# A change to a kernel

A Trainium2 kernel in raw Bass. Each change is traced through the code before it is run; then its result is given, and at the end why.

## The inputs

From the reference program:

~~~python
kernel_name = 'mk_recurrent_d1_jaxref_r8_78caa7'
~~~

The reference program's inputs, by name, type and shape:

~~~text
L0_attn_hidden_states: float32 [2, 1024, 512]
L0_attn_in_proj_w: float32 [10304, 512]
L0_attn_conv_weight: float32 [6144, 4]
L0_attn_conv_bias: float32 [6144]
L0_attn_dt_bias: float32 [64]
L0_attn_A_log: float32 [64]
L0_attn_D: float32 [64]
L0_attn_norm_weight: float32 [4096]
L0_attn_out_proj_w: float32 [512, 4096]
L0_ffn_lora_A: float32 [8, 16, 512]
L0_ffn_lora_B: float32 [8, 512, 16]
L0_ffn_W: float32 [512, 512]
L0_ffn_bias: float32 [512]
L0_ffn_lora_weights: float32 [8]
~~~

## The kernel

This version passes the check below.

~~~python
from contextlib import ExitStack
import concourse.bass as bass
from concourse import mybir
F32 = mybir.dt.float32
F32R = mybir.dt.float32r
ALU = mybir.AluOpType
ACT = mybir.ActivationFunctionType
P = 128
BATCH, SEQ, DM = 2, 1024, 512
HEADS, HD, NS, GROUPS, TAPS = 64, 64, 128, 8, 4
INNER = HEADS * HD
GC = INNER // GROUPS
GH = HEADS // GROUPS
CONV = INNER + 2 * GROUPS * NS
PROJ = INNER + CONV + HEADS
KT = DM // P
XT = GC // P
MT = XT + 2
BLK = 512
NCH = SEQ // P
CPB = BLK // P
NBLK = SEQ // BLK
LORA_N, LORA_R = 8, 16
LORA_SCALE = 32 / 16
EPS = 1e-5
A_LOG_MAX = 88.7
EXP_ZERO = -200.0
class Mark:
    def __init__(self, sem):
        self.sem, self.n = sem, 0
class Slot:
    def __init__(self, buf, mark=None):
        self.buf, self.mark, self.free = buf, mark, []
class Ring:
    def __init__(self, slots):
        self.slots, self.at = slots, -1
    def take(self):
        self.at = (self.at + 1) % len(self.slots)
        return self.slots[self.at]
class Queues:
    def __init__(self):
        self.steps = {k: [] for k in ("tensor", "vector", "scalar", "gpsimd", "sync")}
        self.seen = {k: {} for k in self.steps}
    def do(self, engine, step, after=(), mark=None, by=1):
        for m, n in after:
            if self.seen[engine].get(m, 0) < n:
                self.seen[engine][m] = n
                self.steps[engine].append(lambda e, m=m, n=n: e.wait_ge(m.sem, n))
        if mark is None:
            self.steps[engine].append(step)
            return None
        mark.n += by
        self.steps[engine].append(lambda e: step(e).then_inc(mark.sem, by))
        return mark, mark.n
    def wait(self, engine, after):
        self.do(engine, lambda e: None, after)
    def play(self, engine, e):
        for step in self.steps[engine]:
            step(e)
def build(nc, hidden, w_in_t, conv_w, conv_b, dt_bias, a_log, d_skip, norm_w, w_out_t,
          lora_a, lora_b_t, w_ffn_t, ffn_bias, lora_w, out):
    ctx = ExitStack()
    with ctx:
        def sb(name, shape, dt=F32):
            return ctx.enter_context(nc.sbuf_tensor(name, shape, dt))
        def mark(name):
            return Mark(ctx.enter_context(nc.semaphore(name)))
        def dma_slots(name, shape, n):
            return [Slot(sb(f"{name}{i}", shape), mark(f"landed_{name}{i}")) for i in range(n)]
        q = Queues()
        do = q.do
        decays_d = nc.dram_tensor("decays_d", [BATCH, NCH, HEADS, P], F32).ap()
        totals_d = nc.dram_tensor("totals_d", [BATCH, NCH, HEADS], F32).ap()
        prefix_d = nc.dram_tensor("prefix_d", [P, NCH, P], F32).ap()
        ffn_d = nc.dram_tensor("ffn_d", [BATCH, NCH, P, DM], F32).ap()
        xn_hi = sb("xn_hi", [P, KT, SEQ], F32R)
        xn_lo = sb("xn_lo", [P, KT, SEQ], F32R)
        out_sum = sb("out_sum", [P, NCH, DM])
        wconv_hi = sb("wconv_hi", [P, KT, MT * P], F32R)
        wconv_lo = sb("wconv_lo", [P, KT, MT * P], F32R)
        wgate_hi = sb("wgate_hi", [P, KT, GC], F32R)
        wgate_lo = sb("wgate_lo", [P, KT, GC], F32R)
        wout_hi = sb("wout_hi", [P, XT, DM], F32R)
        wout_lo = sb("wout_lo", [P, XT, DM], F32R)
        stage = Ring(dma_slots("stage", [P, KT * GC], 2))
        xc = Ring([Slot(sb(f"xc{i}", [P, MT, BLK])) for i in range(2)])
        halo = Ring([Slot(sb(f"halo{i}", [P, TAPS - 1 + BLK])) for i in range(3)])
        tails = sb("tails", [P, MT, TAPS - 1])
        decay = Ring(dma_slots("decay", [P, GH * P], 3))
        x_tok = Slot(sb("x_tok", [P, GC]))
        dtx = Ring([Slot(sb(f"dtx{i}", [P, GC])) for i in range(2)])
        skip = Slot(sb("skip", [P, GC]))
        xw = Ring([Slot(sb(f"xw{i}", [P, GC])) for i in range(2)])
        b_tok = Ring([Slot(sb(f"b_tok{i}", [P, NS])) for i in range(2)])
        y = Slot(sb("y", [P, GC]))
        sgate = Slot(sb("sgate", [P, GC]))
        yn = Ring([Slot(sb(f"yn{i}", [P, GC])) for i in range(2)])
        ynt_hi = Slot(sb("ynt_hi", [P, XT, P], F32R))
        ynt_lo = Slot(sb("ynt_lo", [P, XT, P], F32R))
        state = Ring([Slot(sb(f"state{i}", [NS, GC])) for i in range(2)])
        prefix_dt = Slot(sb("prefix_dt", [P, NCH, P]))
        total_bc = Slot(sb("total_bc", [P, NCH * HEADS]))
        prefix_marks = [mark(f"landed_prefix{c}") for c in range(NCH)]
        io = Slot(sb("io", [P, DM]), mark("landed_io"))
        next_x = Slot(sb("next_x", [P, DM])[:, :], mark("landed_next_x"))
        eye8 = sb("eye8", [P, GH, P])
        convw_sb = sb("convw_sb", [P, CONV // P, TAPS])
        convb_sb = sb("convb_sb", [P, CONV // P])
        normw_sb = sb("normw_sb", [P, INNER // P])
        skip_bc = sb("skip_bc", [P, HEADS])
        dtb_sb = sb("dtb_sb", [P, 1])
        nega_sb = sb("nega_sb", [P, 1])
        loraw_sb = sb("loraw_sb", [P, 1])
        half = sb("half", [P, 1])
        stats = sb("stats", [P, NCH, 6])
        mean_var = sb("mean_var", [P, NCH, 2])
        rstd = sb("rstd", [P, NCH])
        square_sum = sb("square_sum", [P, 1])
        mean_square = sb("mean_square", [P, 1])
        rstd_col = sb("rstd_col", [P, 1])
        eye = eye8[:, 0, :]
        def bank(name):
            return ctx.enter_context(nc.psum_tensor(name, [P, 512], F32))
        big = Ring([Slot(bank(f"big{i}")) for i in range(2)])
        turned = Ring([Slot(bank(f"turned{i}")) for i in range(2)])
        ps_g = Slot(bank("ps_g"))
        ps_u = Slot(bank("ps_u"))
        ps_in = Slot(bank("ps_in"))
        ps_cs = Slot(bank("ps_cs"))
        names = """par eye half nega loraw stat mv var rstd norm turn_x hi lo loraB wffn mm_ffn
            ffn_wh ffn_wl ffn_lo biased ffn_act ffn_st mm_dt z absz e u negc lnu ru cru dt da dstart dcopy dz
            pfx st_pfx tot mm_pt pt mm_conv h_full h_head h_tail tap0 taps silu
            w_hi w_lo w_lo_dve wout_scaled mm_t mm_bt mm_g xt bt dtx skip scan M xw mm_cs mm_in mm_u mm_gate cs
            y1 y2 sdec state ssq var2 rstd2 sgate yn mm_ynt hi2 lo2 mm_out osum fin1 fin2 fin3
            stored""".split()
        k = {n: mark("s_" + n) for n in names}
        def three_passes(psum, pairs, after, done):
            n = len(pairs) * 3
            i = 0
            for a_hi, a_lo, b_hi, b_lo in pairs:
                for a, b in ((a_hi, b_hi), (a_hi, b_lo), (a_lo, b_hi)):
                    i += 1
                    tok = do("tensor", lambda e, a=a, b=b, i=i: e.matmul(
                        psum, a, b, start=(i == 1), stop=(i == n)),
                        after if i == 1 else (), done if i == n else None)
            return tok
        small = [(convw_sb[:, :, :], conv_w),
                 (convb_sb[:, :], conv_b),
                 (normw_sb[:, :], norm_w),
                 (skip_bc[:, :], d_skip.partition_broadcast(P)),
                 (dtb_sb[0:HEADS, :], dt_bias), (dtb_sb[HEADS:P, :], dt_bias),
                 (nega_sb[0:HEADS, :], a_log), (nega_sb[HEADS:P, :], a_log),
                 (loraw_sb[:, :], lora_w)]
        for dst, src in small:
            params = do("scalar", lambda e, dst=dst, src=src: e.dma_start(dst, src), (), k["par"], 16)
        zeroed = do("gpsimd", lambda e: e.memset(eye8[:, :, :], 0.0), (), k["eye"])
        eye_ready = do("gpsimd", lambda e: e.affine_select(
            out=eye8[:, :, :], in_=eye8[:, :, :], compare_op=ALU.not_equal, fill=1.0, base=0,
            pattern=[[0, GH], [-1, P]], channel_multiplier=1), [zeroed], k["eye"])
        half_ready = do("gpsimd", lambda e: e.memset(half[:, :], -0.5), (), k["half"])
        t = do("vector", lambda e: e.tensor_scalar(nega_sb[:, :], nega_sb[:, :], A_LOG_MAX, None, ALU.min),
               [params], k["nega"])
        t = do("scalar", lambda e: e.activation(nega_sb[:, :], nega_sb[:, :], ACT.Exp), [t], k["nega"])
        nega_ready = do("vector", lambda e: e.tensor_scalar(nega_sb[:, :], nega_sb[:, :], -1.0, None, ALU.mult),
                        [t], k["nega"])
        loraw_ready = do("vector", lambda e: e.tensor_scalar(loraw_sb[:, :], loraw_sb[:, :], LORA_SCALE, None,
                                                             ALU.mult), [params], k["loraw"])
        w_free = {"conv_x": [], "conv_bc": [], "gate": [], "out": []}
        w_ready = {}
        def in_cols(a, n):
            return w_in_t[:, a:a + n].rearrange("(t p) c -> p t c", p=P)
        def weight(kind, g):
            if kind == "conv_x":
                return [(0, in_cols(INNER + g * GC, GC))], wconv_hi[:, :, 0:GC], wconv_lo[:, :, 0:GC]
            if kind == "conv_bc":
                return ([(i * NS, in_cols(2 * INNER + (i * GROUPS + g) * NS, NS)) for i in range(2)],
                        wconv_hi[:, :, GC:MT * P], wconv_lo[:, :, GC:MT * P])
            if kind == "gate":
                return [(0, in_cols(g * GC, GC))], wgate_hi[:, :, :], wgate_lo[:, :, :]
            if kind == "out":
                return ([(0, w_out_t[g * GC:(g + 1) * GC, :].rearrange("(t p) c -> p t c", p=P))],
                        wout_hi[:, :, :], wout_lo[:, :, :])
            return ([(i * HEADS, in_cols(INNER + CONV, HEADS)) for i in range(2)],
                    wout_hi[:, :, 0:P], wout_lo[:, :, 0:P])
        fetched = {}
        def fetch_weight(kind, g, room=None):
            room = room or stage.take()
            pieces, hi, lo = weight(kind, g)
            cols = sum(src.shape[2] for _, src in pieces)
            raw = room.buf[:, 0:KT * cols].rearrange("p (t c) -> p t c", t=KT)
            for at, src in pieces:
                landed = do("sync", lambda e, at=at, src=src: e.dma_start(raw[:, :, at:at + src.shape[2]], src),
                            room.free, room.mark, 16)
            fetched[kind] = raw, hi, lo, landed, g, room
        def scale_out_weight():
            raw, hi, lo, landed, g, room = fetched["out"]
            for t in range(XT):
                scaled = do("scalar", lambda e, t=t: e.activation(
                    raw[:, t, :], raw[:, t, :], ACT.Copy, scale=normw_sb[:, g * XT + t:g * XT + t + 1]),
                    [landed, params], k["wout_scaled"])
            fetched["out"] = raw, hi, lo, scaled, g, room
        def split_weight(kind, tiles=range(KT), lo_engines=("gpsimd",) * KT):
            raw, hi, lo, landed, g, room = fetched[kind]
            ready = [landed] + w_free["out" if kind == "dt" else kind]
            done = {}
            for t in tiles:
                h = do("scalar", lambda e, t=t: e.activation(hi[:, t, :], raw[:, t, :], ACT.Copy),
                       ready, k["w_hi"])
                eng = lo_engines[t]
                done[eng] = do(eng, lambda e, t=t: e.tensor_tensor(
                    lo[:, t, :], raw[:, t, :], hi[:, t, :].bitcast(F32), ALU.subtract),
                    ready + [h], k["w_lo" if eng == "gpsimd" else "w_lo_dve"])
            room.free = w_ready[kind] = [h] + list(done.values())
        xn_ready = [None] * NCH
        xn_read = [[] for _ in range(NCH)]
        norm_used = [[] for _ in range(NCH)]
        def norm_fetch(b, c, tile):
            tile.landed = do("sync", lambda e: e.dma_start(tile.buf, hidden[b, c * P:(c + 1) * P, :]),
                             tile.free, tile.mark, 16)
        def norm_stats(c, tile):
            t = do("vector", lambda e: e.bn_stats(stats[:, c, :], tile.buf), [tile.landed], k["stat"])
            t = do("vector", lambda e: e.bn_aggr(mean_var[:, c, :], stats[:, c, :]), [t] + norm_used[c], k["mv"])
            t = do("gpsimd", lambda e: e.tensor_scalar(rstd[:, c:c + 1], mean_var[:, c, 1:2], EPS, None, ALU.add),
                   [t], k["var"])
            tile.rstd = do("gpsimd", lambda e: e.tensor_tensor(
                rstd[:, c:c + 1], rstd[:, c:c + 1], half[:, :], ALU.pow), [t, half_ready], k["rstd"])
        def norm_apply(c, tile):
            tile.normed = do("vector", lambda e: e.tensor_scalar(
                tile.buf, tile.buf, mean_var[:, c, 0:1], rstd[:, c:c + 1], ALU.subtract, ALU.mult),
                [tile.rstd], k["norm"])
            norm_used[c] = [tile.normed]
        def norm_turn(c, tile):
            ps = turned.take()
            for t in range(KT):
                tr = do("tensor", lambda e, t=t: e.transpose(
                    ps.buf[:, t * P:(t + 1) * P], tile.buf[:, t * P:(t + 1) * P], eye),
                    [tile.normed, eye_ready] + ps.free, k["turn_x"] if t == KT - 1 else None)
            tile.free = [tr]
            cols = slice(c * P, (c + 1) * P)
            src = ps.buf[:, :].rearrange("p (t c) -> p t c", t=KT)
            tile.hi = do("scalar", lambda e: e.activation(xn_hi[:, :, cols], src, ACT.Copy), [tr] + xn_read[c],
                         k["hi"])
            tile.turned, ps.free = ps, [tile.hi]
        def norm_split(c, tile):
            h, ps = tile.hi, tile.turned
            cols = slice(c * P, (c + 1) * P)
            src = ps.buf[:, :].rearrange("p (t c) -> p t c", t=KT)
            l = do("vector", lambda e: e.tensor_tensor(
                xn_lo[:, :, cols], src, xn_hi[:, :, cols].bitcast(F32), ALU.subtract), [h] + xn_read[c], k["lo"])
            ps.free = [l]
            xn_ready[c] = [h, l]
        small_rooms = [[(decay.slots[i], at) for i in (1, 2) for at in (0, BLK)],
                       [(s, 0) for s in yn.slots + state.slots]]
        def step_sizes(b, j):
            zs, es, us, ds = (s.buf[:, at:at + BLK] for s, at in small_rooms[j])
            free = [m for s, _ in small_rooms[j] for m in s.free]
            hi, lo = wout_hi, wout_lo
            cols = slice(j * BLK, (j + 1) * BLK)
            ps = big.take()
            mm = three_passes(ps.buf[:, :], [(hi[:, t, 0:P], lo[:, t, 0:P], xn_hi[:, t, cols],
                                              xn_lo[:, t, cols]) for t in range(KT)],
                              w_ready["dt"] + block_ready(j) + ps.free, k["mm_dt"])
            z = do("scalar", lambda e, ps=ps, cols=cols: e.activation(
                zs, ps.buf[:, :], ACT.Identity, bias=dtb_sb[:, 0:1]), [mm, params] + free, k["z"])
            ps.free = [z]
            for c in range(j * CPB, (j + 1) * CPB):
                xn_read[c] = [mm]
            w_free["out"] = [mm]
            t = do("vector", lambda e: e.scalar_tensor_tensor(es, zs, -1.0, zs, ALU.mult, ALU.min),
                   [z] + free, k["absz"])
            t = do("scalar", lambda e: e.activation(es, es, ACT.Exp), [t], k["e"])
            yield
            u = do("vector", lambda e: e.tensor_scalar(us, es, 1.0, None, ALU.add), [t] + free, k["u"])
            t = do("vector", lambda e: e.scalar_tensor_tensor(es, us, -1.0, es, ALU.add, ALU.subtract),
                   [u], k["negc"])
            ln = do("scalar", lambda e: e.activation(ds, us, ACT.Ln), [u] + free, k["lnu"])
            ru = do("scalar", lambda e: e.activation(us, ds, ACT.Exp, scale=-1.0), [ln, t], k["ru"])
            yield
            t = do("vector", lambda e: e.tensor_tensor(es, es, us, ALU.mult), [ru], k["cru"])
            t = do("vector", lambda e: e.tensor_tensor(ds, ds, es, ALU.subtract), [t, ln], k["dt"])
            dt = do("vector", lambda e: e.scalar_tensor_tensor(ds, zs, 0.0, ds, ALU.max, ALU.add), [t], k["dt"])
            t = do("vector", lambda e: e.tensor_scalar(us, ds, nega_sb[:, 0:1], EXP_ZERO,
                                                       ALU.mult, ALU.max), [dt, nega_ready], k["da"])
            da = do("scalar", lambda e: e.activation(us, us, ACT.Exp), [t], k["da"])
            yield
            heads = slice(0, HEADS)
            starts = lambda buf: buf.rearrange("p (c i) -> p c i", i=P)[heads, :, 0:1]
            t1 = do("gpsimd", lambda e: e.memset(zs, 0.0), [dt], k["dstart"])
            t0 = do("vector", lambda e: e.tensor_copy(es, us), [da], k["dz"])
            dz = do("vector", lambda e: e.memset(starts(es), 0.0), [t0], k["dz"])
            d1 = do("vector", lambda e: e.tensor_copy(starts(zs), starts(us)), [t1, da], k["dcopy"])
            pfx = do("vector", lambda e: e.tensor_tensor_scan(ds[heads, :], es[heads, :], zs[heads, :], 0.0,
                                                              ALU.mult, ALU.add), [dz, d1, da], k["pfx"])
            first = j * CPB
            std = do("sync", lambda e: e.dma_start(
                decays_d[b, first:first + CPB].rearrange("c h i -> h c i"),
                es[heads, :].rearrange("h (c i) -> h c i", i=P)), [dz], decays_marks[b][j], 16)
            yield
            ps = ps_u
            for i in range(CPB):
                mm = do("tensor", lambda e, i=i, ps=ps: e.transpose(
                    ps.buf[:, i * P:(i + 1) * P], ds[:, i * P:(i + 1) * P], eye),
                    [pfx] + ps.free, k["mm_pt"] if i == CPB - 1 else None)
            cp = do("scalar", lambda e, ps=ps: e.activation(
                prefix_dt.buf[:, first:first + CPB, :], ps.buf[:, :].rearrange("p (c i) -> p c i", i=P),
                ACT.Copy), [mm] + prefix_free[j], k["pt"])
            ps.free = [cp]
            stt = do("sync", lambda e: e.dma_start(totals_d[b:b + 1, first:first + CPB],
                                                   prefix_dt.buf[P - 1:P, first:first + CPB, 0:HEADS]),
                     [cp], totals_marks[b][j], 16)
            if b > 0:
                stp = do("sync", lambda e: e.dma_start(prefix_d[:, first:first + CPB, :],
                                                       prefix_dt.buf[:, first:first + CPB, :]), [cp],
                         prefix_stored[j], 16)
                prefix_free[j] = [stt, stp]
            else:
                loaded = do("sync", lambda e: e.dma_start(
                    total_bc.buf[:, first * HEADS:(first + CPB) * HEADS],
                    totals_d[b, first:first + CPB].rearrange("c h -> (c h)").partition_broadcast(P)),
                    [stt], totals_loaded[j], 16)
                prefix_ready[0][first:first + CPB] = [[cp, loaded]] * CPB
            for s, _ in small_rooms[j]:
                s.free = [mm, std, d1]
            decays_stored[b][j] = [std]
        decays_stored = [[None] * NBLK for _ in range(BATCH)]
        prefix_ready = [[None] * NCH for _ in range(BATCH)]
        prefix_free = [[] for _ in range(NBLK)]
        decays_marks = [[mark(f"st_decays{b}{j}") for j in range(NBLK)] for b in range(BATCH)]
        totals_marks = [[mark(f"st_totals{b}{j}") for j in range(NBLK)] for b in range(BATCH)]
        prefix_stored = [mark(f"st_prefix{j}") for j in range(NBLK)]
        totals_loaded = [mark(f"landed_totals{j}") for j in range(NBLK)]
        def block_ready(j):
            return [m for c in range(j * CPB, (j + 1) * CPB) for m in xn_ready[c]]
        def reload_prefix(c):
            m = prefix_marks[c]
            hs = slice(c * HEADS, (c + 1) * HEADS)
            used = [(k[n], k[n].n) for n in ("cs", "dtx", "sdec")]
            do("sync", lambda e: e.dma_start(prefix_dt.buf[:, c, :], prefix_d[:, c, :]),
               used + [(prefix_stored[c // CPB], 16)], m, 16)
            t = do("sync", lambda e: e.dma_start(total_bc.buf[:, hs], totals_d[1, c].partition_broadcast(P)),
                   used + [(totals_marks[1][c // CPB], 16)], m, 16)
            prefix_ready[1][c] = [t]
        scratch = xc.slots[1].buf[:, :, :].rearrange("p m c -> p (m c)")
        lora_a_sb, lora_b_sb, lora_bs_sb, bias_sb = (scratch[:, i * DM:(i + 1) * DM] for i in range(4))
        room = xc.slots[0].buf[:, :, :].rearrange("p m c -> p (m c)")
        ffn_room = Slot(room[:, 0:KT * DM], mark("landed_ffn"))
        dt_room = Slot(room[:, KT * DM:KT * (DM + P)], mark("landed_dt"))
        def ffn_weights_fetch():
            for dst, src in ((lora_a_sb, lora_a), (lora_b_sb, lora_b_t), (bias_sb, ffn_bias.partition_broadcast(P))):
                got = do("sync", lambda e, dst=dst, src=src: e.dma_start(dst, src), (), k["wffn"], 16)
            raw = ffn_room.buf.rearrange("p (t c) -> p t c", t=KT)
            landed = do("sync", lambda e: e.dma_start(raw, w_ffn_t.rearrange("(t p) c -> p t c", p=P)),
                        (), ffn_room.mark, 16)
            return got, raw, landed
        def ffn_merge(got, raw, landed):
            scaled = do("vector", lambda e: e.tensor_scalar(lora_bs_sb, lora_b_sb, loraw_sb[:, 0:1], None,
                                                            ALU.mult), [got, loraw_ready], k["loraB"])
            for t in range(KT):
                ps = big.take()
                mm = do("tensor", lambda e, t=t, ps=ps: e.matmul(
                    ps.buf[:, :], lora_a_sb[:, t * P:(t + 1) * P], lora_bs_sb, start=True, stop=True),
                    [scaled, got] + ps.free, k["mm_ffn"])
                w = do("vector", lambda e, t=t, ps=ps: e.tensor_tensor(
                    raw[:, t, :], raw[:, t, :], ps.buf[:, :], ALU.add), [mm, landed], k["ffn_wl"])
                ps.free = [w]
                h = do("scalar", lambda e, t=t: e.activation(wgate_hi[:, t, :], raw[:, t, :], ACT.Copy),
                       [w], k["ffn_wh"])
                l = do("gpsimd", lambda e, t=t: e.tensor_tensor(
                    wgate_lo[:, t, :], raw[:, t, :], wgate_hi[:, t, :].bitcast(F32), ALU.subtract),
                    [w, h], k["ffn_lo"])
            xc.slots[0].free = [h, l]
            w_ready["ffn"] = [h, l, got]
        ffn_out = Ring([sgate, x_tok])
        ffn_banks = Ring([ps_in, ps_cs])
        ffn_stored = [mark("ffn_stored0"), mark("ffn_stored1")]
        def ffn_chunk(b, c):
            cols = slice(c * P, (c + 1) * P)
            ps = ffn_banks.take()
            mm = three_passes(ps.buf[:, :], [(xn_hi[:, t, cols], xn_lo[:, t, cols], wgate_hi[:, t, :],
                                              wgate_lo[:, t, :]) for t in range(KT)],
                              w_ready["ffn"] + xn_ready[c] + ps.free, k["mm_ffn"])
            xn_read[c] = [mm]
            w_free["gate"] = [mm]
            return ps, mm
        def ffn_finish(b, c, ps, mm):
            bd = do("vector", lambda e: e.tensor_tensor(y.buf[:, :], ps.buf[:, :], bias_sb, ALU.add),
                    [mm] + y.free, k["biased"])
            ps.free = [bd]
            o = ffn_out.take()
            a = do("scalar", lambda e: e.activation(o.buf[:, :], y.buf[:, :], ACT.Silu), [bd] + o.free, k["ffn_act"])
            y.free = [a]
            o.free = [do("sync", lambda e: e.dma_start(ffn_d[b, c], o.buf[:, :]), [a], ffn_stored[c % 2], 16)]
            xc.slots[1].free = [bd]
        tail_ready = [None] * MT
        pending_taps = []
        def finish_taps(keep=0):
            while len(pending_taps) > keep:
                pending_taps.pop(0)()
        def conv_tile(g, blk, m, slot, ready):
            tile = g * XT + m if m < XT else INNER // P + (m - XT) * GROUPS + g
            cols = slice(blk * BLK, (blk + 1) * BLK)
            mc = slice(m * P, (m + 1) * P)
            ps = big.take()
            mm = three_passes(ps.buf[:, :], [(wconv_hi[:, t, mc], wconv_lo[:, t, mc], xn_hi[:, t, cols],
                                              xn_lo[:, t, cols]) for t in range(KT)],
                              w_ready["conv_x" if m < XT else "conv_bc"] + block_ready(blk) + ps.free, k["mm_conv"])
            h = halo.take()
            hb, acc = h.buf, slot.buf[:, m, :]
            full = do("scalar", lambda e: e.activation(hb[:, TAPS - 1:], ps.buf[:, :], ACT.Copy),
                      [mm] + h.free, k["h_full"])
            t0 = do("scalar", lambda e: e.activation(
                acc, ps.buf[:, :], ACT.Identity, bias=convb_sb[:, tile:tile + 1],
                scale=convw_sb[:, tile, TAPS - 1:TAPS]), [params] + slot.free, k["tap0"])
            ps.free = [t0, full]
            if blk == 0:
                head = do("gpsimd", lambda e: e.memset(hb[:, 0:TAPS - 1], 0.0), h.free, k["h_head"])
            else:
                head = do("gpsimd", lambda e: e.tensor_copy(hb[:, 0:TAPS - 1], tails[:, m, :]),
                          h.free + [tail_ready[m]], k["h_head"])
            h.free = []
            if blk < NBLK - 1:
                tail_ready[m] = do("gpsimd", lambda e: e.tensor_copy(tails[:, m, :], hb[:, BLK:]),
                                   [full, head], k["h_tail"])
                h.free = [tail_ready[m]]
            def taps():
                tok = t0
                for i in range(TAPS - 1):
                    tok = do("vector", lambda e, i=i: e.scalar_tensor_tensor(
                        acc, hb[:, i:i + BLK], convw_sb[:, tile, i:i + 1], acc, ALU.mult, ALU.add),
                        [tok, full, head], k["taps"])
                h.free = h.free + [tok]
                ready[m] = do("scalar", lambda e: e.activation(acc, acc, ACT.Silu), [tok], k["silu"])
            pending_taps.append(taps)
            return mm
        def heads_bc(ap, n=HD):
            return ap.unsqueeze(2).to_broadcast([P, GH, n])
        def by_head(ap):
            return ap.rearrange("p (h c) -> p h c", h=GH)
        def fetch_decays(ch):
            b, g, c = ch["b"], ch["g"], ch["c"]
            d = ch["decay"] = decay.take()
            src = decays_d[b, c, g * GH:(g + 1) * GH, :].rearrange("h i -> (h i)").partition_broadcast(P)
            ch["landed"] = do("sync", lambda e: e.dma_start(d.buf[:, :], src),
                              d.free + decays_stored[b][c // CPB], d.mark, 16)
        def load_stage(ch):
            g, c, slot, ready = ch["g"], ch["c"], ch["slot"], ch["ready"]
            cc = slice((c % CPB) * P, (c % CPB + 1) * P)
            ps = turned.take()
            for m in range(XT):
                tr = do("tensor", lambda e, m=m: e.transpose(
                    ps.buf[:, m * P:(m + 1) * P], slot.buf[:, m, cc], eye),
                    [ready[m], eye_ready] + ps.free, k["mm_t"] if m == XT - 1 else None)
            xt = do("scalar", lambda e: e.activation(x_tok.buf[:, :], ps.buf[:, :], ACT.Copy),
                    [tr] + x_tok.free, k["xt"])
            ps.free = [xt]
            dt_cols = prefix_dt.buf[:, c, HEADS + g * GH:HEADS + (g + 1) * GH]
            dx = ch["dtx"] = dtx.take()
            ch["dtx_t"] = do("vector", lambda e: e.tensor_tensor(
                by_head(dx.buf[:, :]), by_head(x_tok.buf[:, :]), heads_bc(dt_cols), ALU.mult),
                [xt] + prefix_ready[ch["b"]][c] + dx.free, k["dtx"])
            ch["xt"] = xt
            d = ch["decay"]
            sc = do("vector", lambda e: e.tensor_tensor_scan(
                d.buf[:, :], d.buf[:, :], eye8[:, :, :].rearrange("p h i -> p (h i)"), 0.0,
                ALU.mult, ALU.add), [ch["landed"], eye_ready], k["scan"])
            if c < NCH - 1:
                w = ch["xw"] = xw.take()
                ch["xw_t"] = do("vector", lambda e: e.tensor_tensor(
                    by_head(w.buf[:, :]), by_head(dx.buf[:, :]),
                    by_head(d.buf[:, :])[:, :, P - 1:P].to_broadcast([P, GH, HD]), ALU.mult),
                    [ch["dtx_t"], sc] + w.free, k["xw"])
            ch["scan"] = sc
        def mask_stage(ch):
            c, slot, ready = ch["c"], ch["slot"], ch["ready"]
            cc = slice((c % CPB) * P, (c % CPB + 1) * P)
            if c < NCH - 1:
                bt = do("tensor", lambda e: e.transpose(ps_u.buf[:, 0:P], slot.buf[:, XT, cc], eye),
                        [ready[XT]] + ps_u.free, k["mm_bt"])
                b_ = ch["b_tok"] = b_tok.take()
                ch["bt"] = do("scalar", lambda e: e.activation(b_.buf[:, :], ps_u.buf[:, 0:P], ACT.Copy),
                              [bt] + b_.free, k["bt"])
                ps_u.free = [ch["bt"]]
            gm = do("tensor", lambda e: e.matmul(ps_g.buf[:, 0:P], slot.buf[:, XT, cc], slot.buf[:, XT + 1, cc],
                                                 start=True, stop=True),
                    [ready[XT], ready[XT + 1]] + ps_g.free, k["mm_g"])
            ch["gm"] = gm
        def product_stage(ch):
            d = ch["decay"]
            ch["M_t"] = do("vector", lambda e: e.tensor_tensor(
                by_head(d.buf[:, :]), by_head(d.buf[:, :]),
                ps_g.buf[:, 0:P].unsqueeze(1).to_broadcast([P, GH, P]), ALU.mult),
                [ch["scan"], ch["gm"]] + ([ch["xw_t"]] if ch["c"] < NCH - 1 else []), k["M"])
            ps_g.free = [ch["M_t"]]
        def skip_stage(ch):
            g = ch["g"]
            ch["skip_t"] = do("gpsimd", lambda e: e.tensor_tensor(
                by_head(skip.buf[:, :]), by_head(x_tok.buf[:, :]),
                heads_bc(skip_bc[:, g * GH:(g + 1) * GH]), ALU.mult), [ch["xt"], params] + skip.free, k["skip"])
            x_tok.free = [ch["dtx_t"], ch["skip_t"]]
        def gate_stage(ch):
            c = ch["c"]
            cols = slice(c * P, (c + 1) * P)
            ps = big.take()
            mm = three_passes(ps.buf[:, :], [(xn_hi[:, t, cols], xn_lo[:, t, cols], wgate_hi[:, t, :],
                                              wgate_lo[:, t, :]) for t in range(KT)],
                              w_ready["gate"] + xn_ready[c] + ps.free, k["mm_gate"])
            w_free["gate"] = [mm]
            xn_read[c] = [mm, last_conv[c // CPB]]
            ch["sgate_t"] = do("scalar", lambda e: e.activation(sgate.buf[:, :], ps.buf[:, :], ACT.Silu),
                               [mm] + sgate.free, k["sgate"])
            ps.free = [ch["sgate_t"]]
        def mix_stage(ch):
            g, c, slot = ch["g"], ch["c"], ch["slot"]
            cc = slice((c % CPB) * P, (c % CPB + 1) * P)
            dx, mx = ch["dtx"], ch["decay"]
            tok = None
            if c > 0:
                s = ch["state_in"]
                tok = do("tensor", lambda e: e.matmul(ps_cs.buf[:, :], slot.buf[:, XT + 1, cc], s.buf[:, :],
                                                      start=True, stop=True),
                         [ch["state_t"]] + ps_cs.free, k["mm_cs"])
            for h in range(GH):
                n = 2 * HD if h < GH - 1 else HD
                mi = do("tensor", lambda e, h=h, n=n: e.matmul(
                    ps_in.buf[:, h * HD:h * HD + n], mx.buf[:, h * P:(h + 1) * P],
                    dx.buf[:, h * HD:h * HD + n], start=True, stop=True, skip_group_check=True),
                    [ch["M_t"], ch["dtx_t"]] + ps_in.free, k["mm_in"] if h == GH - 1 else None)
            dx.free, mx.free = [mi], [mi]
            if c < NCH - 1:
                w, b_ = ch["xw"], ch["b_tok"]
                mu = do("tensor", lambda e: e.matmul(ps_u.buf[:, :], b_.buf[:, :], w.buf[:, :],
                                                     start=True, stop=True),
                        [ch["xw_t"], ch["bt"]] + ps_u.free, k["mm_u"])
                w.free, b_.free = [mu], [mu]
            ch["last_pe"] = mi
            if c > 0:
                cs = do("vector", lambda e: e.tensor_tensor(
                    by_head(y.buf[:, :]), by_head(ps_cs.buf[:, :]),
                    heads_bc(prefix_dt.buf[:, c, g * GH:(g + 1) * GH]), ALU.mult),
                    [tok] + prefix_ready[ch["b"]][c] + y.free, k["cs"])
                ps_cs.free = [cs]
                y1 = do("vector", lambda e: e.tensor_tensor(y.buf[:, :], ps_in.buf[:, :], y.buf[:, :], ALU.add),
                        [mi, cs], k["y1"])
                ps_in.free = [y1]
            if c < NCH - 1:
                if c > 0:
                    new = ch["state_out"]
                    st = do("vector", lambda e: e.tensor_tensor(
                        new.buf[:, :], ps_u.buf[:, :], new.buf[:, :], ALU.add), [mu, ch["sdec_t"]], k["state"])
                else:
                    new = state.take()
                    st = do("vector", lambda e: e.tensor_copy(new.buf[:, :], ps_u.buf[:, :]),
                            [mu] + new.free, k["state"])
                ps_u.free = [st]
                ch["next"]["state_in"], ch["next"]["state_t"] = new, st
            if c > 0:
                y2 = do("vector", lambda e: e.tensor_tensor(y.buf[:, :], y.buf[:, :], skip.buf[:, :], ALU.add),
                        [y1, ch["skip_t"]], k["y2"])
            else:
                y2 = do("vector", lambda e: e.tensor_tensor(y.buf[:, :], ps_in.buf[:, :], skip.buf[:, :], ALU.add),
                        [mi, ch["skip_t"]] + y.free, k["y2"])
                ps_in.free = [y2]
            skip.free = [y2]
            ch["y2"] = y2
            if c > 0:
                ch["state_in"].free = ch["state_in"].free + [tok]
            if 0 < c + 1 < NCH - 1:
                tot = total_bc.buf[:, (c + 1) * HEADS + g * GH:(c + 1) * HEADS + (g + 1) * GH]
                dec = ch["next"]["state_out"] = state.take()
                ch["next"]["sdec_t"] = do("gpsimd", lambda e: e.tensor_tensor(
                    by_head(dec.buf[:, :]), by_head(new.buf[:, :]), heads_bc(tot), ALU.mult),
                    [st] + prefix_ready[ch["b"]][c + 1] + dec.free, k["sdec"])
                new.free = [ch["next"]["sdec_t"]]
            elif c < NCH - 1:
                new.free = []
        def norm_stage(ch):
            n_ = ch["yn"] = yn.take()
            sq = do("scalar", lambda e: e.activation(n_.buf[:, :], y.buf[:, :], ACT.Square,
                                                     accum_out=square_sum[:, :]),
                    [ch["y2"]] + n_.free + [(k["rstd2"], k["rstd2"].n)], k["ssq"])
            v = do("gpsimd", lambda e: e.tensor_scalar(mean_square[:, :], square_sum[:, :], 1.0 / GC, EPS, ALU.mult, ALU.add),
                   [sq], k["var2"])
            ch["rstd_t"] = do("gpsimd", lambda e: e.tensor_tensor(rstd_col[:, :], mean_square[:, :], half[:, :], ALU.pow),
                              [v, half_ready, (k["yn"], k["yn"].n)], k["rstd2"])
        def gated_stage(ch):
            ch["yn_t"] = do("vector", lambda e: e.scalar_tensor_tensor(
                ch["yn"].buf[:, :], y.buf[:, :], rstd_col[:, 0:1], sgate.buf[:, :], ALU.mult, ALU.mult),
                [ch["rstd_t"], ch["sgate_t"]], k["yn"])
            y.free = [ch["yn_t"]]
            sgate.free = [ch["yn_t"]]
        def turn_stage(ch):
            ps = turned.take()
            for t in range(XT):
                tr = do("tensor", lambda e, t=t: e.transpose(
                    ps.buf[:, t * P:(t + 1) * P], ch["yn"].buf[:, t * P:(t + 1) * P], eye),
                    [ch["yn_t"]] + ps.free, k["mm_ynt"] if t == XT - 1 else None)
            ch["yn"].free = [tr]
            src = ps.buf[:, :].rearrange("p (t c) -> p t c", t=XT)
            h = do("scalar", lambda e: e.activation(ynt_hi.buf[:, :, :], src, ACT.Copy),
                   [tr] + ynt_hi.free, k["hi2"])
            l = do("vector", lambda e: e.tensor_tensor(ynt_lo.buf[:, :, :], src, ynt_hi.buf[:, :, :].bitcast(F32),
                                                       ALU.subtract), [h] + ynt_lo.free, k["lo2"])
            ps.free = [l]
            ch["ynt"] = [h, l]
        def project_stage(ch):
            b, g, c = ch["b"], ch["g"], ch["c"]
            ps = big.take()
            mm = three_passes(ps.buf[:, :], [(ynt_hi.buf[:, t, :], ynt_lo.buf[:, t, :], wout_hi[:, t, :],
                                              wout_lo[:, t, :]) for t in range(XT)],
                              w_ready["out"] + ch["ynt"] + ps.free, k["mm_out"])
            ynt_hi.free = ynt_lo.free = [mm]
            w_free["out"] = [mm]
            acc = out_sum[:, c, :]
            if g == 0:
                o = do("vector", lambda e: e.tensor_copy(acc, ps.buf[:, :]), [mm] + stored[c], k["osum"])
            else:
                o = do("vector", lambda e: e.tensor_tensor(acc, acc, ps.buf[:, :], ALU.add),
                       [mm, sum_ready[c]], k["osum"])
            ps.free = [o]
            sum_ready[c] = o
            if g == GROUPS - 1:
                lf = do("sync", lambda e: e.dma_start(io.buf[:, :], ffn_d[b, c]),
                        io.free + [(m, m.n) for m in ffn_stored], io.mark, 16)
                f = do("gpsimd", lambda e: e.tensor_tensor(acc, acc, io.buf[:, :], ALU.mult), [o, lf], k["fin1"])
                lx = do("sync", lambda e: e.dma_start(io.buf[:, :], hidden[b, c * P:(c + 1) * P, :]),
                        [f], io.mark, 16)
                f = do("gpsimd", lambda e: e.tensor_tensor(acc, acc, io.buf[:, :], ALU.add), [f, lx], k["fin2"])
                io.free = [f]
                stored[c] = [do("sync", lambda e: e.dma_start(out[b, c * P:(c + 1) * P, :], acc), [f],
                                k["stored"], 16)]
        stored = [[] for _ in range(NCH)]
        sum_ready = [None] * NCH
        early_x = [Slot(out_sum[:, c, :], mark(f"landed_x{c}")) for c in range(NCH)]
        tokens = [(b, c) for b in (1, 0) for c in range(NCH)]
        norm_fetch(1, 0, early_x[0])
        norm_fetch(1, 1, early_x[1])
        ffn_raw = ffn_weights_fetch()
        fetch_weight("dt", 0, dt_room)
        for c in range(2, NCH):
            norm_fetch(1, c, early_x[c])
        fetch_weight("conv_x", 0)
        fetch_weight("conv_bc", 0)
        products, chains = {}, []
        lag = 4
        blocks, chunks = [], []
        NG = GROUPS * NBLK * BATCH
        last_conv = [None] * NBLK
        for i in range(NG):
            bl = dict(b=i // (GROUPS * NBLK), g=i // NBLK % GROUPS, blk=i % NBLK, slot=xc.slots[i % 2],
                      ready=[None] * MT)
            blocks.append(bl)
            chunks += [dict(bl, c=bl["blk"] * CPB + j, block=i) for j in range(CPB)]
        for a, nxt in zip(chunks, chunks[1:]):
            a["next"] = nxt
        n = len(chunks)
        early, late = [[], [1], [3], [5]], [[0], [2], [4], []]
        def conv_tiles(nb, tiles):
            if nb == NG:
                return
            bl = blocks[nb]
            for m in tiles:
                mm = conv_tile(bl["g"], bl["blk"], m, bl["slot"], bl["ready"])
                last_conv[bl["blk"]] = mm
                w_free["conv_x" if m < XT else "conv_bc"] = [mm]
                finish_taps(1)
        def swap_weights(i):
            group, at = divmod(i, NCH)
            g, nxt = group % GROUPS, (group + 1) % GROUPS
            left = BATCH * GROUPS - 1 - group
            if at == 0:
                if group > 0:
                    split_weight("gate")
                fetch_weight("out", g)
            if at == 1:
                scale_out_weight()
            if at == 2 and left:
                split_weight("conv_x")
                fetch_weight("conv_bc", nxt)
            if at == 3 and left:
                fetch_weight("gate", nxt)
            if at == 4 and left:
                split_weight("conv_bc")
                if left > 1:
                    fetch_weight("conv_x", (nxt + 1) % GROUPS)
        for s in range(len(tokens) + lag):
            at = lambda back: tokens[s - back] if 0 <= s - back < len(tokens) else None
            if at(0):
                norm_stats(at(0)[1], early_x[at(0)[1]])
            if at(1):
                c = at(1)[1]
                norm_apply(c, early_x[c])
                norm_turn(c, early_x[c])
                if at(1)[0] == 1:
                    norm_fetch(0, c, early_x[c])
            if s == 0:
                split_weight("dt")
                ffn_merge(*ffn_raw)
            if at(2):
                norm_split(at(2)[1], early_x[at(2)[1]])
            if at(3):
                products[s - 3] = ffn_chunk(*at(3))
            if at(4):
                ffn_finish(*at(4), *products.pop(s - 4))
            if at(2) and at(2)[1] % CPB == CPB - 1:
                chains.append(step_sizes(at(2)[0], at(2)[1] // CPB))
            chains = [x for x in chains if next(x, 0) is None]
            if 3 <= s < 7:
                split_weight("conv_x", [s - 3])
            if 8 <= s < 12:
                split_weight("conv_bc", [s - 8])
            if s == 7:
                fetch_weight("gate", 0)
            if s == 12:
                fetch_weight("conv_x", 1)
            if 14 <= s < 14 + MT:
                conv_tiles(0, [s - 14])
        for x in chains:
            for _ in x:
                pass
        split_weight("gate")
        finish_taps()
        fetch_decays(chunks[0])
        behind = n // 2 - NCH + 1
        for i in range(n + 4):
            if i + 1 < n:
                fetch_decays(chunks[i + 1])
            if i < n:
                load_stage(chunks[i])
                conv_tiles(chunks[i]["block"] + 1, early[i % CPB])
            if 0 <= i - behind < NCH:
                norm_stats(i - behind, next_x)
            if i >= 4:
                project_stage(chunks[i - 4])
            if i % NCH == 3 and i < n:
                split_weight("out", lo_engines=("gpsimd", "vector", "gpsimd", "gpsimd"))
            if 3 <= i < n + 3:
                turn_stage(chunks[i - 3])
            if 0 <= i - behind < NCH:
                norm_apply(i - behind, next_x)
            if 1 <= i < n + 1:
                ch = chunks[i - 1]
                gate_stage(ch)
            if i < n:
                mask_stage(chunks[i])
                swap_weights(i)
            if 1 <= i < n + 1:
                mix_stage(ch)
                norm_stage(ch)
                if ch["c"] % CPB == CPB - 1:
                    ch["slot"].free = [ch["last_pe"]]
            if 0 <= i - behind < NCH:
                norm_turn(i - behind, next_x)
                norm_split(i - behind, next_x)
                reload_prefix(i - behind)
            if 0 <= i + 1 - behind < NCH:
                norm_fetch(1, i + 1 - behind, next_x)
            if i < n:
                product_stage(chunks[i])
                skip_stage(chunks[i])
                conv_tiles(chunks[i]["block"] + 1, late[i % CPB])
                if i % CPB == CPB - 1:
                    finish_taps()
            if 1 <= i < n + 1:
                gated_stage(chunks[i - 1])
        q.wait("sync", [(m, m.n) for m in [k["stored"]] + decays_marks[0] + decays_marks[1] + totals_marks[0] + totals_marks[1]
                         + prefix_stored + ffn_stored])
        block = ctx.enter_context(nc.Block())
        @block.sync
        def _(e):
            q.play("sync", e)
        @block.scalar
        def _(e):
            q.play("scalar", e)
        @block.vector
        def _(e):
            q.play("vector", e)
        @block.gpsimd
        def _(e):
            q.play("gpsimd", e)
        @block.tensor
        def _(e):
            q.play("tensor", e)
def kernel(L0_attn_hidden_states, L0_attn_in_proj_w, L0_attn_conv_weight, L0_attn_conv_bias, L0_attn_dt_bias,
           L0_attn_A_log, L0_attn_D, L0_attn_norm_weight, L0_attn_out_proj_w, L0_ffn_lora_A, L0_ffn_lora_B,
           L0_ffn_W, L0_ffn_bias, L0_ffn_lora_weights):
    import numpy as np
    import concourse.bacc as bacc
    from concourse.bass_utils import run_bass_kernel_spmd
    lay = np.ascontiguousarray
    arrays = {
        "hidden": lay(L0_attn_hidden_states),
        "w_in_t": lay(np.asarray(L0_attn_in_proj_w).T),
        "conv_w": lay(np.asarray(L0_attn_conv_weight).reshape(CONV // P, P, TAPS).transpose(1, 0, 2)),
        "conv_b": lay(np.asarray(L0_attn_conv_bias).reshape(CONV // P, P).T),
        "dt_bias": lay(L0_attn_dt_bias).reshape(HEADS, 1),
        "a_log": lay(L0_attn_A_log).reshape(HEADS, 1),
        "d_skip": lay(L0_attn_D),
        "norm_w": lay(np.asarray(L0_attn_norm_weight).reshape(INNER // P, P).T),
        "w_out_t": lay(np.asarray(L0_attn_out_proj_w).T),
        "lora_a": lay(L0_ffn_lora_A).reshape(LORA_N * LORA_R, DM),
        "lora_b_t": lay(np.asarray(L0_ffn_lora_B).transpose(0, 2, 1)).reshape(LORA_N * LORA_R, DM),
        "w_ffn_t": lay(np.asarray(L0_ffn_W).T),
        "ffn_bias": lay(L0_ffn_bias),
        "lora_w": lay(np.repeat(np.asarray(L0_ffn_lora_weights), LORA_R)).reshape(LORA_N * LORA_R, 1),
    }
    nc = bacc.Bacc("TRN2", target_bir_lowering=False, num_devices=1)
    args = [nc.dram_tensor(name, a.shape, mybir.dt.from_np(a.dtype), kind="ExternalInput").ap()
            for name, a in arrays.items()]
    out = nc.dram_tensor("out", (BATCH, SEQ, DM), F32, kind="ExternalOutput").ap()
    build(nc, *args, out)
    r = run_bass_kernel_spmd(nc, [arrays], core_ids=[0])
    return r.results[0]["out"]
~~~

## The check

Each version is built for the chip and then run in the instruction-level simulator with its race detector on. The run must end, and the outputs must be finite and agree with the reference within bounds. A version can fail by a data race, a semaphore race, a deadlock, NaN or inf, wrong values, a read of memory that it has not written, or a refusal by the build. The simulator fills memory that was never written with NaN and refuses most reads of bytes that still belong to an earlier tile.

## Change 1, to the kernel above

~~~diff
--- before.py
+++ after.py
@@ -182,7 +182,7 @@
                         wout_hi[:, :, :], wout_lo[:, :, :])
             return ([(i * HEADS, in_cols(INNER + CONV, HEADS)) for i in range(2)],
                     wout_hi[:, :, 0:P], wout_lo[:, :, 0:P])
-        fetched = {}
+        fetched, splitting = {}, {}
         def fetch_weight(kind, g, room=None):
             room = room or stage.take()
             pieces, hi, lo = weight(kind, g)
@@ -202,7 +202,7 @@
         def split_weight(kind, tiles=range(KT), lo_engines=("gpsimd",) * KT):
             raw, hi, lo, landed, g, room = fetched[kind]
             ready = [landed] + w_free["out" if kind == "dt" else kind]
-            done = {}
+            done = splitting.setdefault((kind, g), {})
             for t in tiles:
                 h = do("scalar", lambda e, t=t: e.activation(hi[:, t, :], raw[:, t, :], ACT.Copy),
                        ready, k["w_hi"])
@@ -249,11 +249,12 @@
                 xn_lo[:, :, cols], src, xn_hi[:, :, cols].bitcast(F32), ALU.subtract), [h] + xn_read[c], k["lo"])
             ps.free = [l]
             xn_ready[c] = [h, l]
-        small_rooms = [[(decay.slots[i], at) for i in (1, 2) for at in (0, BLK)],
-                       [(s, 0) for s in yn.slots + state.slots]]
+        small_rooms = [[(s, s.buf[:, at:at + BLK]) for s in decay.slots[1:] for at in (0, BLK)],
+                       [(s, s.buf[:, 0:BLK]) for s in (io, next_x, io, yn.slots[1])]]
+        small_rooms[1][2] = Slot(None), prefix_dt.buf[:, CPB:, :].rearrange("p c i -> p (c i)")
         def step_sizes(b, j):
-            zs, es, us, ds = (s.buf[:, at:at + BLK] for s, at in small_rooms[j])
-            free = [m for s, _ in small_rooms[j] for m in s.free]
+            zs, es, us, ds = (room for _, room in small_rooms[j])
+            free = [m for s, _ in small_rooms[j] for m in s.free] + prefix_free[j]
             hi, lo = wout_hi, wout_lo
             cols = slice(j * BLK, (j + 1) * BLK)
             ps = big.take()
@@ -266,6 +267,7 @@
             for c in range(j * CPB, (j + 1) * CPB):
                 xn_read[c] = [mm]
             w_free["out"] = [mm]
+            yield
             t = do("vector", lambda e: e.scalar_tensor_tensor(es, zs, -1.0, zs, ALU.mult, ALU.min),
                    [z] + free, k["absz"])
             t = do("scalar", lambda e: e.activation(es, es, ACT.Exp), [t], k["e"])
@@ -506,6 +508,9 @@
                               w_ready["gate"] + xn_ready[c] + ps.free, k["mm_gate"])
             w_free["gate"] = [mm]
             xn_read[c] = [mm, last_conv[c // CPB]]
+            ch["gate"] = ps, mm
+        def gate_act(ch):
+            ps, mm = ch["gate"]
             ch["sgate_t"] = do("scalar", lambda e: e.activation(sgate.buf[:, :], ps.buf[:, :], ACT.Silu),
                                [mm] + sgate.free, k["sgate"])
             ps.free = [ch["sgate_t"]]
@@ -701,8 +706,8 @@
                 products[s - 3] = ffn_chunk(*at(3))
             if at(4):
                 ffn_finish(*at(4), *products.pop(s - 4))
-            if at(2) and at(2)[1] % CPB == CPB - 1:
-                chains.append(step_sizes(at(2)[0], at(2)[1] // CPB))
+            if at(3) and at(3)[1] % CPB == CPB - 1:
+                chains.append(step_sizes(at(3)[0], at(3)[1] // CPB))
             chains = [x for x in chains if next(x, 0) is None]
             if 3 <= s < 7:
                 split_weight("conv_x", [s - 3])
@@ -714,12 +719,10 @@
                 fetch_weight("conv_x", 1)
             if 14 <= s < 14 + MT:
                 conv_tiles(0, [s - 14])
-        for x in chains:
-            for _ in x:
-                pass
+        finish_taps()
         split_weight("gate")
-        finish_taps()
         fetch_decays(chunks[0])
+        lo_engines = ("gpsimd", "vector", "gpsimd", "gpsimd")
         behind = n // 2 - NCH + 1
         for i in range(n + 4):
             if i + 1 < n:
@@ -732,7 +735,7 @@
             if i >= 4:
                 project_stage(chunks[i - 4])
             if i % NCH == 3 and i < n:
-                split_weight("out", lo_engines=("gpsimd", "vector", "gpsimd", "gpsimd"))
+                split_weight("out", [0, 1], lo_engines)
             if 3 <= i < n + 3:
                 turn_stage(chunks[i - 3])
             if 0 <= i - behind < NCH:
@@ -742,6 +745,11 @@
                 gate_stage(ch)
             if i < n:
                 mask_stage(chunks[i])
+            if i % NCH == 3 and i < n:
+                split_weight("out", [2, 3], lo_engines)
+            if 1 <= i < n + 1:
+                gate_act(ch)
+            if i < n:
                 swap_weights(i)
             if 1 <= i < n + 1:
                 mix_stage(ch)
@@ -762,6 +770,9 @@
                     finish_taps()
             if 1 <= i < n + 1:
                 gated_stage(chunks[i - 1])
+            if i < 2:
+                for _ in range(2):
+                    chains = [x for x in chains if next(x, 0) is None]
         q.wait("sync", [(m, m.n) for m in [k["stored"]] + decays_marks[0] + decays_marks[1] + totals_marks[0] + totals_marks[1]
                          + prefix_stored + ffn_stored])
         block = ctx.enter_context(nc.Block())
~~~

### Trace

1. Hunks in order.
 - `splitting` dict: `done` becomes persistent per `(kind, g)`, feeding `w_ready[kind]` and `room.free`.
 - `small_rooms`: j=0 keeps decay slots 1 and 2. j=1 moves from yn/state slots to io (`zs`), next_x (`es`), the second half of prefix_dt (`us`) and yn1 (`ds`). `free` gains `prefix_free[j]`.
 - One more `yield`, after `mm_dt` and `z`.
 - `gate_stage` loses its Silu, which becomes `gate_act`.
 - Chains start at `at(3)` instead of `at(2)`.
 - The loop draining the chains is removed, and `finish_taps()` precedes `split_weight("gate")`.
 - `split_weight("out")` is cut into tiles [0,1] and [2,3].
 - `gate_act` is called after `mask_stage` and the second split.
 - Two passes over `chains` at the end of i=0 and i=1.

2. Persistent `done`. For conv_x in the prologue, four calls share one dict, and the gpsimd entry is overwritten each time with a higher count. For "out" the first call writes gpsimd (tile 0) and vector (tile 1). The second writes gpsimd (tiles 2, 3) and keeps vector tile 1. Without the dict the vector token would be lost, and with it `w_ready["out"]` is [h3, gpsimd3, vector1]. In batch 1 the same key returns old tokens, but the first call overwrites both engines before `project_stage` reads them.

3. Does anything use the half-made "out" entry? Between the two calls come `turn_stage`, `norm_apply`, `gate_stage` and `mask_stage`. None takes a stage slot or reads `w_ready["out"]`. `project_stage` of i=3 mod 8 runs before the first half (at i=11 it is chunk 7, last of the old group), and the next one runs at i+1. The gate fetch at `at == 3` takes stage slot 0, where "out" lies: takes are conv_x 0, conv_bc 1, gate 0, conv_x 1, out 0, conv_bc 1, gate 0. `swap_weights` follows the second half, so `room.free` is complete.

4. Chain timing. The generator has five yields, so six `next` calls. With c=3 or 7 reached at `at(3)`:
 - (b1,j0): s=6..11
 - (b1,j1): s=10..15
 - (b0,j0): s=14..19
 - (b0,j1): s=18, 19, then two at i=0 and two at i=1
 The prologue runs s=0..19. The sixth call exhausts the last chain at the end of i=1, so removing the drain loses no segment.

5. Is a room reused too early? (b0,j0) computes `free` at s=14, after (b1,j0) set it at s=11. (b0,j1) computes it at s=18, after s=15. `prefix_free[1]` is then [stt, stp] of b=1. Good for both.

6. `us` inside prefix_dt[:, 4:8]. For b=1 the old contents are nothing. Its `cp` later overwrites `us`. Readers of `us` are `t0` and `d1`; `pfx` waits `[dz, d1, da]`, the transposes wait `pfx`, and `cp` waits `mm`. For b=0 the first write, `u`, waits `[t] + free`, and `free` holds stt and stp, the DMAs that read b=1's prefix values. This is the hazard the added `prefix_free[j]` closes. Width: 4*128 = 512 columns, equal to BLK, contiguous.

7. Does the main loop read prefix_dt chunks 4..7 while they are scratch? `load_stage` reads chunk 4 at i=4; `sdec` for c+1=4 is issued in mix of chunk 3, at i=4. `prefix_ready[0][4:8]` is set at the end of i=1. `fetch_decays(chunks[4])` is issued at i=3 and adds `decays_stored[0][1]`, also set by then. Chunks 0..3 use entries set at s=19.

8. yn1 as `ds`. The yn ring gives yn0 at i=1 (chunk 0) and yn1 at i=2. yn1's `free` becomes [mm, std, d1] at the end of i=1, and `mm` is the last transpose reading `ds`. io is first taken at g=7; next_x is first fetched at i=56 (behind = 57). Its `free` includes std, the DMA that reads `es`. `zs` in io is last read by `pfx`, covered by `mm`. State slots start untouched, and the first writer `st` finds its slot's `free` empty.

9. ps_u at the end of i=1. In that iteration `mask_stage(1)` transposes into it and sets `[bt]`; `mix_stage(0)` writes it after `[bt]` and leaves `[st]`. The chain's four transposes wait `[pfx] + ps.free` = st, then `cp` becomes the free token that `mask_stage(2)` waits for. Tensor, vector and scalar accesses to this bank are thus separated by waits, as the Trainium skill's PSUM page asks for per bank.

10. Decay slots: chunk 0 takes slot 0; chunk 1 takes slot 1 at i=0 with (b0,j0)'s `free`, set at s=19; chunk 2 takes slot 2 at i=1. All follow that chain's last segment.

11. xn overwrites. `mm_dt` of (b1,j0) is issued at s=6, and b=0's chunk 0 overwrites its columns at s=9 with `xn_read[0] = [mm_dt]`. At s=6 `ffn_chunk(1,3)` comes before the chain starts, so the later token covers it; the TensorE page states that matmuls complete in program order. For j=1: s=10 against s=13. `block_ready(0)` at s=14 sees b=0's tokens up to chunk 3, split at s=13.

12. dt weights in wout: the last `mm_dt` is at s=18 and sets `w_free["out"]`; the "out" split at i=3 waits for it.

13. Shared semaphores in overlapping chains. At s=10 and 11 the older chain does segments 5 and 6 (dstart, dz, dcopy, pfx, mm_pt, pt), the newer does 1 and 2 (mm_dt, z, absz, e). No mark is in both. `k["da"]` takes increments from vector and scalar, but vector's `t0` in segment 5 waits the scalar one before the next chain's vector increment in segment 4: s=18 against i=0 for the last pair. Could "da" be met by a foreign increment? Its two increments are chained, so no.

14. `gate_act`. Between `gate_stage` and it there is no `big.take()`, so the bank's stale `free` is not consulted. On scalar, `bt` now precedes the Silu. `bt` needs a transpose queued behind the gate matmuls, and those need nothing from the Silu. The "out" split's `ready` holds only the scaled data and earlier matmuls: `mm_dt` at i=3, project matmuls later. `gated_stage` reads `ch["sgate_t"]` after it is set. For i=n `gate_act` still runs.

15. Deadlock in general: every `after` token is returned by a `do` already queued or names a count already queued, so one total order satisfies all queues. `finish_taps()` before the gate split keeps that property.

16. Operands: rooms are [128, 512] fp32 SBUF; `next_x.buf` is already an AP and slices again. No buffer or semaphore is added. Closures capture generator locals that do not change after use, and `ps` is bound by default argument.

17. Weighing: no fault found. The riskiest access is (b0,j1) writing `us` over prefix_dt[:, 4:8] while b=1's stores may still read it, closed by `+ prefix_free[j]`. Next is ps_u shared with the main loop, closed by `[pfx] + ps.free`. The forecast is a pass.

Verdict before the run: it passes the check (chance of passing: 90 in 100).

### Result

The version passed the check.

## Why change 1 passed

A near version failed with a data race:

~~~text
RaceCondition: Single-core race (core 0)
WRITE(yn1) without proper synchronization with prior op READ(yn1) which is PE instruction #514, but this WRITE is only synchronized with PE instructions through #501.
Prior Instruction I-13698 :  PE Matmult wait:S[s_state]>=2 out=[dt.float32@ps_u_set:[[512, 128], [1, 128]]] in=[dt.float32@eye8_set:[[1024, 128], [1, 128]], dt.float32@yn1_set:[[512, 128], [1, 128]]] start_tensor_calc=True stop_tensor_calc=True is_transpose=True tile_size=(128, 128) tile_position=(0, 0) 
[cut]
~~~

From that version to this one:

~~~diff
--- before.py
+++ after.py
@@ -268,4 +268,5 @@
                 xn_read[c] = [mm]
             w_free["out"] = [mm]
+            yield
             t = do("vector", lambda e: e.scalar_tensor_tensor(es, zs, -1.0, zs, ALU.mult, ALU.min),
                    [z] + free, k["absz"])
@@ -770,5 +771,7 @@
             if 1 <= i < n + 1:
                 gated_stage(chunks[i - 1])
-            chains = [x for x in chains if next(x, 0) is None]
+            if i < 2:
+                for _ in range(2):
+                    chains = [x for x in chains if next(x, 0) is None]
         q.wait("sync", [(m, m.n) for m in [k["stored"]] + decays_marks[0] + decays_marks[1] + totals_marks[0] + totals_marks[1]
                          + prefix_stored + ffn_stored])
~~~

The tight place is `yn1`, which now serves as `ds` for the second size chain of batch 0 and is also the second slot of the `yn` ring. `norm_stage` takes `yn0` for chunk 0 at i=1 and `yn1` for chunk 1 at i=2. Its Square waits for `n_.free`. That helps only if the chain has already run `s.free = [mm, std, d1]`.

In this version the chain has five yields and so six segments. They run at s=18 and 19, two at the end of i=0 and two at the end of i=1. The transposes that read `ds` are therefore queued, and their token stored, before i=2.

The near version had five segments, at s=18, 19, i=0, 1 and 2. Its transposes came at the end of i=2, after Square and `gated_stage` for chunk 1. The message's PE read into `ps_u` waits `S[s_state]>=2`; the second state increment belongs to chunk 1, which fits i=2. The message does not print the writer; it is likely Square or the gated write of chunk 1.

The deciding rule comes from the code: a `free` list protects only a writer queued after the list is set. The original kernel drained all chains before its main loop.

On a chip. No chip run of this version is shown, and a pass in the simulator leaves that open.

The trace in hindsight. The forecast was right. Step 8 decided it, with step 4's count: `yn1` is taken at i=2 and its `free` is set at the end of i=1. Step 6 is false where it says "Readers of `us` are `t0` and `d1`": `negc`, `lnu`, `cru` and the in-place Exp on `us` read it too, and those are ordered by `[ln, t]`, `[t]` and `[dt, nega_ready]`, so the conclusion stands. Step 17 named prefix_dt as the riskiest access, while the near failure lay in `yn1`. The pass settles the doubts about prefix_dt, `ps_u` and the split "out" weight in the simulator only. No step rested on left-out lines.

To carry over. When a staged chain that borrows ring slots is moved into the main loop, count its segments against the calls that advance it, and check that the one setting `free` is queued before the ring's next taker of that slot.
